# A change to a kernel

A Trainium2 kernel in raw Bass. Each change is traced through the code before it is run; then its result is given, and at the end why.

## The inputs

From the reference program:

~~~python
kernel_name = 'mk_seq_preln_d1_jaxref_r4_775e1c'
~~~

The reference program's inputs, by name, type and shape:

~~~text
L0_attn_x: float32 [16, 512, 256]
L0_attn_alpha: float32 []
L0_attn_Wq: float32 [256, 256]
L0_attn_bq: float32 [256]
L0_attn_Wk: float32 [256, 256]
L0_attn_bk: float32 [256]
L0_attn_Wv: float32 [256, 256]
L0_attn_bv: float32 [256]
L0_attn_W_o: float32 [16, 16, 16]
L0_attn_Wfc: float32 [256, 256]
L0_attn_bfc: float32 [256]
L0_ffn_W1: float32 [8, 256, 512]
L0_ffn_b1: float32 [8, 512]
L0_ffn_W3: float32 [8, 256, 512]
L0_ffn_b3: float32 [8, 512]
L0_ffn_W2: float32 [8, 512, 256]
L0_ffn_b2: float32 [8, 256]
L0_ffn_Wg: float32 [256, 8]
L0_ffn_bg: float32 [8]
L0_ffn_Wf: float32 [256, 256]
L0_ffn_bf: float32 [256]
~~~

## The kernel

This version passes the check below. Parts that the changes do not touch are left out, as marked.

~~~python
import numpy as np
import concourse.bass as bass
from concourse import mybir
from contextlib import ExitStack
F32 = mybir.dt.float32
F16 = mybir.dt.float16
BF16 = mybir.dt.bfloat16
I32 = mybir.dt.int32
U32 = mybir.dt.uint32
U16 = mybir.dt.uint16
ALU = mybir.AluOpType
ACT = mybir.ActivationFunctionType
AX = mybir.AxisListType
P = 128
B, S, D, H, HD = 16, 512, 256, 16, 16
MAX_W, MIN_W = 120, 24
HALF_MAX = MAX_W // 2
NT = S // P
NC = D // P
PAIRS = H // 2
Q = 64
NK = S // Q
ROUNDS = 2 * NK
WIN = Q + 2 * HALF_MAX
MAX_LEAD = 3
VALUE_LAG = 2
HELD = 6
EPS = 1e-5
NE, HID, TOPK = 8, 512, 2
FT = 256
# ... lines 31 to 35 left out
KC = HID // P
TOKENS = B * S
# ... lines 38 to 53 left out
N_MATS, MAT = 3, NC * HID
assert MAT == KC * D
def window(k):
    lo, hi = max(0, Q * k - HALF_MAX), min(S, Q * k + Q + HALF_MAX)
    return lo, hi, lo - (Q * k - HALF_MAX)
def exists(b):
    return 0 <= b < B
def wait(eng, sem, value):
    if value <= 0:
        return
    eng.wait_ge(sem, value)
def after(eng, sem, value):
# ... lines 66 to 82 stand in the diff
            if exists(i + ahead):
                order.append((stage, i + ahead, k))
    return {job: n for n, job in enumerate(order)}
JOBS = shared_bank_jobs()
def job(stage, b, k):
    n = JOBS[(stage, b, k)]
    return n % 2, n // 2, n // 2 + 1
def filled(eng, s_full, stage, b, k):
    if exists(b):
        bank, _, value = job(stage, b, k)
        eng.wait_ge(s_full[bank], value)
def taken(eng, s_free, stage, b, k):
    if exists(b):
        bank, _, value = job(stage, b, k)
        eng.wait_ge(s_free[bank], value)
def max_round(i, n):
    r = ROUNDS * (i + 1) + n + MAX_LEAD
    return r if MAX_LEAD <= r < ROUNDS * B else None
def value_round(i, n):
    r = ROUNDS * i + n - VALUE_LAG
    return r if 0 <= r < ROUNDS * B else None
def loaded_expert(i):
    return (i + 1) // 2 if i % 2 and 0 <= (i + 1) // 2 < NE else None
# ... lines 106 to 114 left out
def build_setup(nc, io, keep):
    with ExitStack() as ctx:
        def sb(name, shape, dt=F32):
            return ctx.enter_context(nc.sbuf_tensor(name, shape, dt))
        def sem(name):
            return ctx.enter_context(nc.semaphore(name))
# ... lines 121 to 128 left out
        last2 = sb("last2", [B, 2, D])
# ... lines 130 to 141 left out
        w2_t = [sb(f"w2_t{p}", [P, NC, HID]) for p in range(2)]
        w2f = [sb(f"w2f{p}", [P, KC, D]) for p in range(2)]
# ... lines 144 to 147 left out
        p_w2t = ctx.enter_context(nc.psum_tensor("p_w2t", [P, 2, NC, HID], F32))
        p_w2f = ctx.enter_context(nc.psum_tensor("p_w2f", [P, 2, KC, D], F32))
        s_w2 = [sem(f"s_w2in{p}") for p in range(2)]
        s_w2f = [sem(f"s_w2fst{p}") for p in range(2)]
        s_b2c = sem("s_b2c")
        s_b2, s_b2a, s_b2p, s_id, s_wt, s_wtc, s_wf, s_wfc, s_wcc, s_bias = (
            sem(n) for n in ("s_b2", "s_b2a", "s_b2p", "s_id", "s_wt", "s_wtc", "s_wfp", "s_wfc", "s_wcc", "s_bias"))
        s_ld, s_wo, s_wz, s_mag, s_all, s_iota, s_exp, s_exped, s_wc, s_flu = (
            sem(n) for n in ("s_ld", "s_wo", "s_wz", "s_mag", "s_all", "s_iota", "s_exp", "s_exped", "s_wc", "s_flu"))
# ... lines 157 to 159 left out
        def _(sp):
# ... lines 161 to 166 left out
            for k, n in enumerate(("bq", "bk")):
# ... lines 168 to 170 left out
            for n, dst in (("bfc", keep["bfc_row"]), ("bf", keep["bf_row"])):
                sp.dma_start(dst[:], io[n].rearrange("(a n) -> a n", a=1).to_broadcast([P, D])).then_inc(s_ld, 16)
            sp.dma_start(keep["bg_row"][:], io["bg"].rearrange("(a n) -> a n", a=1).to_broadcast([P, 8])).then_inc(s_ld, 16)
            sp.dma_start(keep["wg"][:], io["Wg"].rearrange("(c p) n -> p c n", p=P)).then_inc(s_ld, 16)
            sp.dma_start(last2[:], io["x"][:, S - 2:S, :]).then_inc(s_ld, 16)
            sp.dma_start(alpha[:], io["alpha"].to_broadcast([P, 1])).then_inc(s_ld, 16)
            for k in range(2):
                sp.dma_start(first2[:, k:k + 1], io["x"][0:1, S - 2 + k, 0:1].to_broadcast([P, 1])).then_inc(s_ld, 16)
            for k, n in enumerate(("b1", "b3")):
                sp.dma_start(keep["b13"][:, k, :, :], io[n].rearrange("e (m p) -> p e m", p=P), allow_slow_non_contiguous=True).then_inc(s_ld, 16)
            sp.wait_ge(s_wz, 1)
            for h in range(H):
                p0, e, half, seg = HD * (h % PAIRS), h % 2, h // 2 % 2, h // 4 % 2
                c0 = 32 * (2 * e + seg) + HD * half
                sp.dma_start(wo_blocks[p0:p0 + HD, h // PAIRS, c0:c0 + HD],
# ... lines 186 to 189 left out
        def _(pool):
# ... lines 191 to 194 left out
            nc.gpsimd.memset(keep["half"][:], 0.5)
# ... lines 196 to 216 left out
        def _(act):
# ... lines 218 to 230 left out
            for e in range(NE):
# ... lines 232 to 236 left out
                nc.scalar.activation(w2f[e % 2][:], p_w2f[:, e % 2], ACT.Copy).then_inc(s_wfc, 1)
                act.wait_ge(s_wfc, e + 1)
                act.dma_start(io["w2f"][e], w2f[e % 2][:].rearrange("p c d -> p (c d)")).then_inc(s_w2f[e % 2], 16)
# ... lines 240 to 253 left out
            def transposes(e):
                pe.wait_ge(s_w2[e % 2], 16 * (e // 2 + 1))
                for c in range(NC):
                    for k in range(KC):
                        last = nc.tensor.transpose(p_w2t[:, e % 2, c, P * k:P * k + P], w2[e % 2][:, k, P * c:P * c + P], keep["ident"][:])
                last.then_inc(s_wt, 1)
# ... lines 260 to 286 left out
        def _(dve):
# ... lines 288 to 323 left out
            nc.vector.tensor_scalar(dist[Q:P, :], dist[Q:P, :], float(Q), None, ALU.add)
# ... lines 325 to 335 left out
            nc.vector.tensor_scalar(sg[:, 3:4], fluct_all[:], 1.0 / (B * D), None, ALU.mult)
# ... lines 337 to 363 left out
            nc.vector.scalar_tensor_tensor(keep["unscale"][:, 3:4], mag_pow[:, M_BQ:M_BQ + 1], 1.0 / float(np.sqrt(HD)),
                                           mag_pow[:, M_BK:M_BK + 1], ALU.mult, ALU.mult)
            for k, n in enumerate(("q", "k", "v")):
                nc.vector.tensor_scalar(keep[f"w{n}_hi"][:], w_in[n][:], mag_inv[:, k:k + 1], None, ALU.mult)
            dve.drain()
            for k, n in enumerate(("q", "k", "v")):
# ... lines 370 to 384 left out
def build_attention(nc, io, keep):
    with ExitStack() as ctx:
# ... lines 387 to 390 left out
        def sem(name):
            return ctx.enter_context(nc.semaphore(name))
        xt = [sb(f"x_in{p}", [P, NT, D]) for p in range(HELD)]
        xn = sb("xn", [P, NT, D])
        x2 = sb("x2_sb", [P, NT, D])
        x2n = sb("x2n", [P, NT, D])
        rows = [sb(f"rows{p}", [P, NT, ROW], F16) for p in range(3)]
        xh = [sb(f"xh{p}", [P, NC, S], F16) for p in range(2)]
        xl = [sb(f"xl{p}", [P, NC, S], F16) for p in range(2)]
        qf = sb("qf", [P, 4, S])
        qk_hi = sb("qk_hi", [P, 4, S], F16)
        qk_lo = sb("qk_lo", [P, 4, S], F16)
        probs = [sb(f"probs{p}", [P, 4, WIN]) for p in range(3)]
        out_t = sb("out_t", [P, 2, S])
        att_t = sb("att_t", [P, S])
        sums = sb("sums", [P, 2, S // 32])
        att = sb("att", [P, NC, S])
        xt2 = sb("xt2", [P, NC, S])
        m_rows = sb("m_rows", [Q, P], F16)
# ... lines 410 to 425 left out
        qs, ks, v, mx = keep["qs"], keep["ks"], keep["v"], keep["mx"]
# ... lines 427 to 429 left out
        mags, w_pow = sb("mags", [P, NE, N_MATS]), sb("w_pow", [P, NE, N_MATS])
        bound = sb("bound", [P, 2, NE])
        s_tab, s_mags, s_fill = sem("s_tab"), sem("s_mags"), sem("s_fill_first")
        w_mat = sb("w_mat", [P, N_MATS, MAT])
        w_hi, w_lo = keep["w_first"]
        w_sum = sb("w_sum", [P, N_MATS])
        w_mag, w_all, w_inv = sb("w_mag", [P, N_MATS]), sb("w_all", [P, N_MATS]), sb("w_inv", [P, N_MATS])
        w_rows = sb("w_rows", [P, P, N_MATS])
        s_magw, s_magr, s_wsum = sem("s_magw"), sem("s_magr"), sem("s_wsum")
        s_wld, s_wmag, s_wall, s_winv, s_whi, s_wlo, s_wst = (
            sem(n) for n in ("s_wld", "s_wmag", "s_wall", "s_winv", "s_whi", "s_wlo", "s_wst"))
        p_max = pb("p_max", [P, 2, 512])
        p_exp = pb("p_exp", [P, 2, 512])
# ... lines 443 to 451 stand in the diff
        s_lg, s_ge, s_ch, s_xo = sem("s_lg"), sem("s_ge"), sem("s_ch"), sem("s_xo")
        s_mv1, s_rs1, s_xn = sem("s_mv1"), sem("s_rs1"), sem("s_xn")
        s_mv2, s_rs2, s_x2n = sem("s_mv2"), sem("s_rs2"), sem("s_x2n")
        s_full = [sem(f"s_full{p}") for p in range(2)]
        s_free = [sem(f"s_free{p}") for p in range(2)]
        s_xh, s_qk = sem("s_xh"), sem("s_qk")
        s_sc, s_mx = sem("s_sc"), sem("s_mx")
        s_st, s_pr, s_pv = sem("s_st"), sem("s_pr"), sem("s_pv")
        s_placed, s_noted = sem("s_placed"), sem("s_noted")
# ... lines 461 to 468 stand in the diff
        def _(sp):
            def after_round(i, n):
                if exists(i):
# ... lines 472 to 550 stand in the diff
            def rstd(var, rs):
                return nc.gpsimd.tensor_tensor(rs[:], var[:], keep["neg_half"][:], ALU.pow)
            def norm(b):
                pool.wait_ge(s_mv1, b + 1)
                wait(pool, s_xn, b)
                rstd(var1, rs1)
                pool.drain()
                nc.gpsimd.tensor_tensor(shift1[:], less1[:], rs1[:], ALU.mult).then_inc(s_rs1, 1)
            def split_qk(b, k):
                taken(pool, s_free, "QK", b, k)
                nc.gpsimd.tensor_tensor(qk_lo[:, k, :], qf[:, k, :], qk_hi[:, k, :], ALU.subtract).then_inc(s_qk, 1)
            def note(b):
# ... lines 563 to 568 left out
                nc.gpsimd.tensor_scalar(keep["token"][:], keep["token"][:], float(S), 0.0, ALU.add, ALU.add)
# ... lines 570 to 582 left out
            def all_magnitudes(e):
                pool.wait_ge(s_wsum, e + 1)
                nc.gpsimd.tensor_tensor(w_all[:], w_sum[:], keep["half"][:], ALU.pow).then_inc(s_wall, 1)
            def low_weights(e, k):
                pool.wait_ge(s_whi, 3 * e + k + 1)
                nc.gpsimd.tensor_tensor(w_lo[:, k, :], w_mat[:, k, :], w_hi[:, k, :], ALU.subtract).then_inc(s_wlo, 1)
            def residual_bias(b):
                pool.wait_ge(s_xn, b + 1)
                nc.gpsimd.tensor_tensor(xt[b % HELD][:], xt[b % HELD][:], keep["bfc_row"][:, None, :].to_broadcast([P, NT, D]), ALU.add).then_inc(s_res, 1)
            def second_norm(b):
                pool.wait_ge(s_mv2, b + 1)
                rstd(var2, rs2).then_inc(s_rs2, 1)
# ... lines 595 to 608 stand in the diff
                    all_magnitudes(split_expert(i))
                if stored_expert(i) is not None:
# ... lines 611 to 630 stand in the diff
                    for j in range(TOPK):
                        scatter(i - 2, j)
                if split_expert(i) is not None:
                    low_weights(split_expert(i), 0)
                    low_weights(split_expert(i), 1)
            for p in range(3):
                pool.wait_ge(s_scat[p], 16 * TOPK * NT * len(range(p, B, 3)))
        @block.scalar
        def _(act):
            def norm(b):
                act.wait_ge(s_rs1, b + 1)
                filled(act, s_full, "T", b - 1, 1)
                for t in range(NT):
                    last = nc.scalar.activation(xn[:, t, :], xt[b % HELD][:, t, :], ACT.Identity, bias=shift1[:, t:t + 1], scale=rs1[:, t:t + 1])
                last.then_inc(s_xn, 1)
            def transposed_hi(b, c):
                if c == 0:
                    filled(act, s_full, "V", b - 2, 1)
                bank, _, full = job("T", b, c)
                act.wait_ge(s_full[bank], full)
# ... lines 651 to 658 stand in the diff
                nc.scalar.activation(qk_hi[:, k, :], p_sh[:, bank, :], ACT.Identity, bias=keep["qk_bias"][:, k:k + 1],
                                     scale=unscale[:, k // 2:k // 2 + 1]).then_inc(s_free[bank], 1)
            def scaled_values(b, k):
                if k == 0:
                    wait(act, s_pv, ROUNDS * (b - 2))
                bank, _, full = job("V", b, k)
                act.wait_ge(s_full[bank], full)
                nc.scalar.activation(v[b % 3][:, 4 * k:4 * k + 4, :, 0:HD].rearrange("p j u d -> p (j u) d"),
                                     p_sh[:, bank, :].rearrange("p (n d) -> p n d", d=HD), ACT.Copy, scale=unscale[:, 2:3]).then_inc(s_free[bank], 1)
            def exps(b, n):
                r = ROUNDS * b + n
                lo, hi, _ = window(n % NK)
                act.wait_ge(s_st, r + 1)
                wait(act, s_pv, r - 2)
# ... lines 673 to 675 left out
            def maxima(b):
                bank, _, full = job("M", b, 0)
                act.wait_ge(s_full[bank], full)
                wait(act, s_mrow, 16 * MROW_DMAS * b)
                nc.scalar.activation(m_rows[:], p_sh[0:Q, bank, 0:P], ACT.Copy, scale=-1.0 / M_SCALE).then_inc(s_free[bank], 1)
            def gate_operand(b, c):
                bank, _, full = job("G", b, c)
                act.wait_ge(s_full[bank], full)
                nc.scalar.activation(xt2[:, c, :], p_sh[:, bank, :], ACT.Copy).then_inc(s_free[bank], 1)
            def high_rows(b):
                act.wait_ge(s_x2n, b + 1)
                wait(act, s_scat[b % 3], 128 * (b // 3))
                nc.scalar.activation(rows[b % 3][:, :, 0:D], x2n[:], ACT.Copy).then_inc(s_hi2, 1)
# ... lines 689 to 699 stand in the diff
                    act.dma_start(mag_dram[e], w_mag[:]).then_inc(s_magw, 16)
                else:
                    act.wait_ge(s_magw, 16 * e + 16)
                    wait(act, s_wsum, e)
# ... lines 704 to 711 stand in the diff
                if k == 0:
                    act.wait_ge(s_winv, e + 1)
                nc.scalar.activation(w_mat[:, k, :], w_mat[:, k, :], ACT.Copy, scale=w_inv[:, k:k + 1])
                act.drain()
                nc.scalar.activation(w_hi[:, k, :], w_mat[:, k, :], ACT.Copy).then_inc(s_whi, 1)
# ... lines 717 to 744 stand in the diff
                    if exists(i - 1):
                        if n in (10, 11):
                            gate_operand(i - 1, n - 10)
# ... lines 748 to 755 stand in the diff
                        if n in (0, 2):
                            spread_magnitudes(split_expert(i), n // 2)
                        if n in (10, 13, 14):
                            scaled_weights(split_expert(i), (10, 13, 14).index(n))
        @block.vector
        def _(dve):
# ... lines 762 to 772 left out
            def normalise(dst, x, mv, rs):
                for t in range(NT):
                    last = nc.vector.tensor_scalar(dst[:, t, :], x[:, t, :], mv[:, t, 0:1], rs[:, t:t + 1], ALU.subtract, ALU.mult)
                return last
            def first_stats(b):
                dve.drain()
                for t in range(NT):
                    nc.vector.bn_aggr(mv1[:, t, :], st1[:, t, :])
                dve.drain()
                wait(dve, s_rs1, b)
# ... lines 783 to 789 stand in the diff
                dve.wait_ge(s_xh, 2 * b + c + 1)
                nc.vector.tensor_tensor(xl[b % 2][:, c, :], p_sh[:, bank, :], xh[b % 2][:, c, :],
                                        ALU.subtract).then_inc(s_free[bank], 1)
# ... lines 793 to 804 left out
            def row_max(r):
                b, gk, k = r // ROUNDS, r % ROUNDS // NK, r % NK
                lo, hi, _ = window(k)
                if r % ROUNDS == 0:
                    filled(dve, s_full, "M", b - 2, 0)
                dve.wait_ge(s_sc, r + 1)
                maxes = mx[:, b % 2, 0:Q].rearrange("p (e s k) -> p e s k", e=2, k=NK)[:, :, 2 * gk:2 * gk + 2, k]
                nc.vector.tensor_reduce(out=maxes, in_=p_max[:, :, 0:2 * WIN].rearrange("p e (s w) -> p e s w", s=2)[:, :, :, 0:hi - lo],
                                        axis=AX.X, op=ALU.max).then_inc(s_mx, 1)
            def take_out(b, gk):
                if gk == 0:
                    filled(dve, s_full, "D", b - 1, 1)
                dve.wait_ge(s_pv, ROUNDS * b + NK * gk + NK)
                for half in range(2):
                    nc.vector.transpose(out_t[:, half, :], p_out[:, half, :]).then_inc(s_taken, 1)
            def divide(b, gk):
                dve.drain()
                blocks = out_t[:].rearrange("p h (c r) -> p h c r", r=32)
                nc.vector.reciprocal(sums[:], blocks[:, :, :, HD])
                dve.drain()
                nc.vector.tensor_tensor(att_t[:].rearrange("p (c h d) -> p h c d", h=2, d=HD), blocks[:, :, :, 0:HD],
                                        sums[:, :, :, None].to_broadcast([P, 2, S // 32, HD]), ALU.mult)
                dve.drain()
                nc.vector.transpose(att[:, gk, :], att_t[:]).then_inc(s_att, 1)
# ... lines 829 to 835 stand in the diff
                                        xt[b % HELD][:, 2 * k:2 * k + 2, :], ALU.add).then_inc(s_free[bank], 1)
            def second_norm(b):
                dve.wait_ge(s_rs2, b + 1)
                filled(dve, s_full, "G", b - 1, 1)
                wait(dve, s_lo2, b)
                normalise(x2n, x2, mv2, rs2).then_inc(s_x2n, 1)
            def residual_out(b):
                dve.drain()
                nc.vector.tensor_tensor(x2[:], x2[:], keep["bf_row"][:, None, :].to_broadcast([P, NT, D]), ALU.add).then_inc(s_xo, 1)
            def logits(b):
                bank, _, full = job("G", b, 2)
# ... lines 847 to 860 left out
            def choose(b, j):
                dve.drain()
                if j == 0:
                    wait(dve, s_noted, b)
# ... lines 865 to 878 left out
            def place(b):
                bank, _, full = job("R", b, 0)
# ... lines 881 to 890 left out
                wait(dve, s_scat[b % 3], 128 * (b // 3))
# ... lines 892 to 914 left out
            def expert_scales():
# ... lines 916 to 934 left out
                nc.vector.tensor_tensor(keep["undo"][:], keep["undo13"][:, 0, :], keep["undo13"][:, 1, :], ALU.mult)
                nc.vector.tensor_tensor(keep["b13"][:, 0], keep["b13"][:, 0], over_parts(keep["undo13"][:, 1, :]), ALU.mult)
# ... lines 937 to 947 stand in the diff
                row_max(r)
            for i in STEPS:
                for n in range(ROUNDS):
# ... lines 951 to 959 stand in the diff
                        if n in (3, 4):
                            choose(i - 2, n - 3)
                    if exists(i - 1):
# ... lines 963 to 968 left out
                        if n == 7:
                            dve.drain()
                            part_stats(x2, st2, range(NT))
# ... lines 972 to 1000 left out
        def _(pe):
            def shared(stage, b, k):
                bank, free, _ = job(stage, b, k)
                wait(pe, s_free[bank], free)
                return bank
            def transposes(stage, b, c, src, ready):
                bank = shared(stage, b, c)
                if c == 0:
                    pe.wait_ge(ready, b + 1)
                for t in range(NT):
                    last = nc.tensor.transpose(p_sh[:, bank, P * t:P * t + P], src[:, t, P * c:P * c + P], keep["ident"][:])
                last.then_inc(s_full[bank], 1)
            def project(b, k):
                n, m = "qk"[k // 2], k % 2
                bank = shared("QK", b, k)
                if k == 0:
                    for c in range(NC):
                        taken(pe, s_free, "T", b, c)
                terms = [(keep[f"w{n}_hi"], xh), (keep[f"w{n}_hi"], xl), (keep[f"w{n}_lo"], xh)]
                for j, (w, x) in enumerate(terms):
                    for c in range(NC):
                        last = nc.tensor.matmul(p_sh[:, bank, :], w[:, c, P * m:P * m + P], x[b % 2][:, c, :],
                                                start=(j == 0 and c == 0), stop=(j == 2 and c == NC - 1))
                last.then_inc(s_full[bank], 1)
            def values(b, k):
                terms = [(xh, keep["wv_hi"]), (xh, keep["wv_lo"]), (xl, keep["wv_hi"])]
                bank = shared("V", b, k)
                for j in range(4):
                    q0 = Q * (4 * k + j)
                    for term, (x, w) in enumerate(terms):
                        for c in range(NC):
                            for half in range(2):
                                last = nc.tensor.matmul(p_sh[Q * half:Q * half + Q, bank, P * j:P * j + P], x[b % 2][:, c, q0:q0 + Q],
                                                        w[:, c, P * half:P * half + P], start=(term == 0 and c == 0),
                                                        stop=(term == 2 and c == NC - 1), tile_position=(0, Q * half), skip_group_check=True)
                last.then_inc(s_full[bank], 1)
            def masked_scores(scores, n, left, right, depth):
                gk, k = n // NK, n % NK
                lo, hi, off = window(k)
                for e in range(2):
                    for half in range(2):
                        out = scores[Q * half:Q * half + Q, e, 0:2 * WIN].rearrange("p (s w) -> p s w", s=2)[:, :, 0:hi - lo]
                        nc.tensor.matmul(out, keep["ident_bf"][Q * e:Q * e + Q, Q * e:Q * e + Q],
                                         keep["mask"][Q * e:Q * e + Q, None, off:off + hi - lo].to_broadcast([Q, 2, hi - lo]), start=True,
                                         stop=False, tile_position=(Q * e, Q * half), skip_group_check=True)
# ... lines 1046 to 1052 stand in the diff
                return last
            def score_for_max(r):
                b, n = r // ROUNDS, r % ROUNDS
                if n % NK == 0:
                    pe.wait_ge(s_stack[n // NK][b % 2], 16 * STACK_DMAS * (b // 2 + 1))
                wait(pe, s_mx, r)
                masked_scores(p_max, n, qs[b % 2], ks[b % 2], 3 * HD).then_inc(s_sc, 1)
            def score_for_exp(b, n):
                if n == 0:
                    pe.wait_ge(s_mrow, 16 * MROW_DMAS * (b + 1))
                wait(pe, s_pr, ROUNDS * b + n)
                masked_scores(p_exp, n, ks[b % 2], qs[b % 2], 3 * HD + 1).then_inc(s_st, 1)
            def weigh_values(r):
                b, gk, k = r // ROUNDS, r % ROUNDS // NK, r % NK
                lo, hi, _ = window(k)
                if r % ROUNDS == 0:
                    for j in range(2):
                        taken(pe, s_free, "V", b, j)
                if k == 0:
                    wait(pe, s_taken, 2 * (2 * b + gk))
                pe.wait_ge(s_pr, r + 1)
                for g in range(4):
                    for half in range(2):
                        rows_of = slice(Q * half, Q * half + Q)
                        last = nc.tensor.matmul(p_out[32 * g:32 * g + 32, half, lo:hi], v[b % 3][rows_of, k, 4 * gk + g, :],
                                                probs[r % 3][rows_of, g, 0:hi - lo], start=(k == 0), stop=(k == NK - 1),
                                                tile_position=(Q * half, 32 * g), skip_group_check=True)
                last.then_inc(s_pv, 1)
            def transpose_max(b):
                bank = shared("M", b, 0)
# ... lines 1083 to 1093 left out
            def gate_logits(b):
                bank = shared("G", b, 2)
                for c in range(NC):
                    taken(pe, s_free, "G", b, c)
# ... lines 1098 to 1102 left out
            def rank(b):
                bank = shared("R", b, 0)
# ... lines 1105 to 1107 left out
                    nc.tensor.matmul(p_sh[:, bank, NT * NE:NT * NE + NE], keep["ones_bf"][:], chosen[:, t, :], start=(t == 0), stop=(t == NT - 1))
                for shift in range(1, NT):
                    nc.tensor.matmul(p_sh[:, bank, NE * shift:NE * NT], keep["ones_bf"][:], flat[:, 0:NE * (NT - shift)], start=(shift == 1), stop=False,
# ... lines 1111 to 1121 stand in the diff
                for n in range(ROUNDS):
                    r = max_round(i, n)
                    if r is not None:
                        score_for_max(r)
                    if exists(i):
                        score_for_exp(i, n)
# ... lines 1128 to 1143 stand in the diff
                        if n in (10, 11):
                            transposes("G", i - 1, n - 10, x2n, s_x2n)
                        if n == 14:
# ... lines 1147 to 1149 left out
def build_kept(nc, ctx):
    def sb(name, shape, dt=F32):
        return ctx.enter_context(nc.sbuf_tensor(name, shape, dt))
    keep = {"ident": sb("ident", [P, P]), "ident_h": sb("ident_h", [P, P], F16), "bf_row": sb("bf_row", [P, D]),
            "runs": sb("runs", [P, NE]), "expert_row": sb("expert_row", [P, NE])}
    return keep
def build_attention_kept(nc, ctx, keep):
    def sb(name, shape, dt=F32):
        return ctx.enter_context(nc.sbuf_tensor(name, shape, dt))
    for n in ("q", "k", "v"):
        keep[f"w{n}_hi"] = sb(f"w{n}_hi", [P, NC, D], F16)
        keep[f"w{n}_lo"] = sb(f"w{n}_lo", [P, NC, D], F16)
# ... lines 1162 to 1172 left out
    keep["half"] = sb("half", [P, N_MATS])
    keep["unscale"] = sb("unscale", [P, 4])
    keep["qk_bias"] = sb("qk_bias", [P, 2 * NC])
    keep["qs"] = [sb(f"qs{p}", [P, PAIRS, S], F16) for p in range(2)]
    keep["ks"] = [sb(f"ks{p}", [P, PAIRS, S], F16) for p in range(2)]
    keep["v"] = [sb(f"v{p}", [P, NK, H // 2, 2 * HD]) for p in range(3)]
    keep["mx"] = sb("mx", [P, 2, P])
def build_experts(nc, io, kept):
    with ExitStack() as ctx:
# ... lines 1182 to 1185 left out
        def sem(name):
            return ctx.enter_context(nc.semaphore(name))
        w = [kept["w_first"]] + [[sb(f"w_{n}{e}", [P, N_MATS, MAT], F16) for n in ("hi", "lo")] for e in range(1, NE)]
# ... lines 1189 to 1191 left out
        xt = sb("xt_parts", [P, 2, NC, FT], F16)
# ... lines 1193 to 1195 left out
        h = [sb(f"h_{n}", [P, KC, FT], F16) for n in ("hi", "lo")]
# ... lines 1197 to 1200 left out
        s_w = [sem(f"s_w{e}") for e in range(NE)]
        s_fill, s_rows, s_words, s_tc = sem("s_fill"), sem("s_rows"), sem("s_words"), sem("s_tc")
        s_h, s_t1, s_p, s_silu, s_lo = (sem(n) for n in ("s_h13", "s_t1", "s_prod", "s_silu", "s_hlo"))
        s_r, s_y, s_yw, s_tick = sem("s_result"), sem("s_y"), sem("s_yw"), sem("s_tick")
        s_sc = [sem(f"s_ysc{b}") for b in range(NB)]
# ... lines 1206 to 1223 left out
        def _(sp):
            def weights(e):
                for part in range(2):
                    sp.dma_start(w[e][part][:], io["w_split"][e, part].rearrange("p (k c) -> p k c", k=N_MATS)).then_inc(s_w[e], 16)
# ... lines 1228 to 1244 left out
        def _(pe):
            def hidden(e, p, m):
# ... lines 1247 to 1250 left out
                for k in range(2):
                    for n, (a, x) in enumerate(((0, 0), (0, 1), (1, 0))):
                        for c in range(NC):
                            last = nc.tensor.matmul(p_h[:, m % KC, k, :], w[e][a][:, k, HID * c + P * m:HID * c + P * m + P], xt[:, x, c, :],
                                                    start=(n == 0 and c == 0), stop=(n == 2 and c == NC - 1))
                last.then_inc(s_h, 1)
            def result(e, g, m):
# ... lines 1258 to 1261 left out
                for b in range(NB):
                    for n, (a, v) in enumerate(((0, 0), (0, 1), (1, 0))):
# ... lines 1264 to 1326 left out
        def _(dve):
            def copy_columns(g):
                dve.wait_ge(s_rows, 32 * g + 32)
                after(dve, s_h, KC * g)
                nc.vector.tensor_copy(xt[:], columns[:].bitcast(F16)).then_inc(s_tc, 1)
# ... lines 1332 to 1400 left out
def build_program(nc, io):
    io = dict(io)
    io["routed"] = nc.dram_tensor("routed", [NE * REGION, ROW], U16, kind="Internal").ap()
    io["w2f"] = nc.dram_tensor("w2f_scratch", [NE, P, MAT], F32, kind="Internal").ap()
    io["w_split"] = nc.dram_tensor("w_split", [NE, 2, P, N_MATS * MAT], F16, kind="Internal").ap()
    io["w_mags"] = nc.dram_tensor("w_mags", [NE, P, N_MATS], F32, kind="Internal").ap()
# ... lines 1407 to 1418 left out
def kernel(**inputs):
# ... lines 1420 to 1424 left out
    arrays, io = {}, {}
    for name, given in _INS.items():
# ... lines 1427 to 1438 left out
        io[name] = nc.dram_tensor(f"in_{name}", a.shape, _mybir.dt.from_np(a.dtype), kind="ExternalInput").ap()
    io["out"] = nc.dram_tensor("out_0", [B, S, D], _mybir.dt.float32, kind="ExternalOutput").ap()
# ... lines 1441 to 1443 left out
~~~

## The check

Each version is built for the chip and then run in the instruction-level simulator with its race detector on. The run must end, and the outputs must be finite and agree with the reference within bounds. A version can fail by a data race, a semaphore race, a deadlock, NaN or inf, wrong values, a read of memory that it has not written, or a refusal by the build. The simulator fills memory that was never written with NaN and refuses most reads of bytes that still belong to an earlier tile.

## Change 1, to the kernel above

~~~diff
--- before.py
+++ after.py
@@ -66,17 +66,19 @@
     if isinstance(value, int) and value <= 0:
         return
     eng.wait_ge(sem, value)
-LEAD_BATCHES = 2
+LEAD_BATCHES = 1
 FIRST_STEP, LAST_STEP = -1, B + 1
 PROMPT = B - 3
-JOB_SLOTS = {0: ("V", 1, 0), 1: ("V", 1, 1), 2: ("T", 3, 0), 3: ("T", 3, 1), 4: ("D", -1, 0), 5: ("D", -1, 1), 6: ("QK", 3, 0),
-             7: ("R", -2, 0), 9: ("QK", 3, 1), 10: ("G", -1, 0), 11: ("G", -1, 1), 12: ("QK", 3, 2), 13: ("M", 1, 0),
-             14: ("G", -1, 2), 15: ("QK", 3, 3)}
+QK_ORDER = (0, 2, 1, 3)
+QK_SLOTS = (3, 6, 9, 12)
+JOB_SLOTS = {0: ("T", 2, 0), 1: ("T", 2, 1), 2: ("V", 1, 0), 3: ("QK", 2, 0), 4: ("D", -1, 0), 5: ("D", -1, 1), 6: ("QK", 2, 2),
+             7: ("R", -2, 0), 8: ("V", 1, 1), 9: ("QK", 2, 1), 10: ("G", -1, 0), 11: ("G", -1, 1), 12: ("QK", 2, 3), 13: ("M", 1, 0),
+             14: ("G", -1, 2)}
 def shared_bank_jobs():
     order = []
     for b in range(LEAD_BATCHES):
         order.extend(("T", b, c) for c in range(NC))
-        order.extend(("QK", b, k) for k in range(4))
+        order.extend(("QK", b, k) for k in QK_ORDER)
     for i in range(FIRST_STEP, LAST_STEP + 1):
         for n in sorted(JOB_SLOTS):
             stage, ahead, k = JOB_SLOTS[n]
@@ -443,9 +445,7 @@
         p_out = pb("p_out", [P, 2, 512])
         p_sh = pb("p_sh", [P, 2, 512])
         mag_dram = nc.dram_tensor("mag_dram", [NE, P, N_MATS], F32, kind="Internal").ap()
-        qk_dram = nc.dram_tensor("qk_dram", [2, 2, NC, 2, 3, Q, S], F16, kind="Internal").ap()
         s_x = [sem(f"s_x{p}") for p in range(2)]
-        s_stage = [sem(f"s_stage{w}") for w in range(2)]
         s_stack = [[sem(f"s_stack{gk}{p}") for p in range(2)] for gk in range(2)]
         s_mrow = sem("s_mrow")
         s_x2st, s_scat = sem("s_x2st"), [sem(f"s_scat{p}") for p in range(3)]
@@ -461,8 +461,8 @@
         s_att, s_res, s_hi2, s_lo2 = sem("s_att"), sem("s_res"), sem("s_hi2"), sem("s_lo2")
         s_taken = sem("s_taken")
         block = ctx.enter_context(nc.Block())
-        STACK_DMAS, STAGE_DMAS = 4, 6
-        MROW_DMAS = 4
+        STACK_DMAS = 12
+        MROW_DMAS = 8
         HALF = PAIRS // 2
         STEPS = range(FIRST_STEP, LAST_STEP + 1)
         @block.sync
@@ -472,79 +472,72 @@
                     sp.wait_ge(s_st, ROUNDS * i + n + 1)
             def load_x(b):
                 taken(sp, s_free, "D", b - HELD, 1)
-                sp.dma_start(xt[b % HELD][:], io["x"][b].rearrange("(t p) d -> p t d", p=P)).then_inc(s_x[b % 2], 16)
-            def stage(b, w):
-                sp.wait_ge(s_qk, 4 * b + 2 * w + 2)
-                for term, src in enumerate(((qk_hi, qk_lo, qk_hi), (qk_hi, qk_hi, qk_lo))[w]):
-                    for e in range(2):
-                        sp.dma_start(qk_dram[b % 2, w, :, e, term].rearrange("g p s -> p g s"),
-                                     src[Q * e:Q * e + Q, 2 * w:2 * w + 2, :]).then_inc(s_stage[w], 16)
+                for t in range(NT):
+                    sp.dma_start(xt[b % HELD][:, t, :], io["x"][b, P * t:P * t + P, :]).then_inc(s_x[b % 2], 16)
             def stack(b, gk, w):
                 dst = (qs, ks)[w][b % 2]
                 wait(sp, s_st, ROUNDS * (b - 2) + NK * gk + NK)
-                sp.wait_ge(s_stage[w], 16 * STAGE_DMAS * (b + 1))
-                for e in range(2):
-                    src = qk_dram[b % 2, w, gk, e].rearrange("r (d h s) t -> (r d) h (s t)", d=HD, h=2)
-                    sp.dma_start(dst[Q * e:Q * e + 3 * HD, :, :].rearrange("p (h g s) t -> p g h (s t)", h=2, g=2)[:, gk],
-                                 src).then_inc(s_stack[gk][b % 2], 16)
+                sp.wait_ge(s_qk, 4 * b + 2 * gk + w + 1)
+                for term, src in enumerate(((qk_hi, qk_lo, qk_hi), (qk_hi, qk_hi, qk_lo))[w]):
+                    for e in range(2):
+                        p0 = Q * e + HD * term
+                        sp.dma_start(dst[p0:p0 + HD, HALF * gk:HALF * gk + HALF, :],
+                                     src[Q * e:Q * e + Q, 2 * w + gk, :]).then_inc(s_stack[gk][b % 2], 16)
             def store_high_weights(e):
-                sp.wait_ge(s_whi, 3 * e + 3)
-                sp.dma_start(io["w_split"][e, 0], w_hi[:].rearrange("p k c -> p (k c)")).then_inc(s_wst, 16)
+                for k in range(N_MATS):
+                    sp.wait_ge(s_whi, 3 * e + k + 1)
+                    sp.dma_start(io["w_split"][e, 0][:, MAT * k:MAT * k + MAT], w_hi[:, k, :]).then_inc(s_wst, 16)
                 sp.dma_start(io["w_mags"][e], w_all[:]).then_inc(s_wst, 16)
             def store_low_weights(e):
-                sp.wait_ge(s_wlo, 3 * e + 3)
-                sp.dma_start(io["w_split"][e, 1], w_lo[:].rearrange("p k c -> p (k c)")).then_inc(s_wst, 16)
+                for k in range(N_MATS):
+                    sp.wait_ge(s_wlo, 3 * e + k + 1)
+                    sp.dma_start(io["w_split"][e, 1][:, MAT * k:MAT * k + MAT], w_lo[:, k, :]).then_inc(s_wst, 16)
             def store_max(b):
                 taken(sp, s_free, "M", b, 0)
                 for e in range(2):
                     p0 = Q * e + 3 * HD
-                    for half in range(2):
-                        sp.dma_start(qs[b % 2][p0:p0 + 1, HALF * half:HALF * half + HALF, :].rearrange("a g (k q) -> a (g k) q", q=Q),
-                                     m_rows[Q // 2 * e:Q // 2 * e + Q // 2, Q * half:Q * half + Q]).then_inc(s_mrow, 16)
+                    for gk in range(2):
+                        for half in range(2):
+                            pair, row = HALF * gk + 2 * half, Q // 2 * e + 2 * NK * gk
+                            sp.dma_start(qs[b % 2][p0:p0 + 1, pair:pair + 2, :].rearrange("a s (k q) -> a (s k) q", q=Q),
+                                         m_rows[row:row + 2 * NK, Q * half:Q * half + Q]).then_inc(s_mrow, 16)
             def store(b):
                 sp.wait_ge(s_xo, b + 1)
-                sp.dma_start(io["out"][b].rearrange("(t p) d -> p t d", p=P), x2[:]).then_inc(s_x2st, 16)
-            load_x(0)
-            load_x(1)
-            for b in range(LEAD_BATCHES):
-                stage(b, 0)
-                load_x(b + 2)
-                stage(b, 1)
-                for gk in range(2):
+                for t in range(NT):
+                    sp.dma_start(io["out"][b, P * t:P * t + P, :], x2[:, t, :]).then_inc(s_x2st, 16)
+            for b in range(4):
+                load_x(b)
+            for gk in range(2):
+                for w in range(2):
+                    stack(0, gk, w)
+            for i in STEPS:
+                if 1 <= i + 1 < B and i > FIRST_STEP:
                     for w in range(2):
-                        stack(b, gk, w)
-            for i in STEPS:
-                if 2 <= i + 1 < B:
-                    stack(i + 1, 1, 0)
-                    after_round(i, 1)
-                    stack(i + 1, 1, 1)
+                        stack(i + 1, 1, w)
                 if stored_expert(i) is not None:
+                    after_round(i, 2)
                     store_high_weights(stored_expert(i))
-                if exists(i + 2) and i > FIRST_STEP:
-                    after_round(i, 2)
-                    stage(i + 2, 1)
                 if exists(i + 5):
                     after_round(i, 4)
                     load_x(i + 5)
                 if stored_expert(i) is not None:
+                    after_round(i, 5)
                     store_low_weights(stored_expert(i))
-                if exists(i + 2) and i > FIRST_STEP:
+                if 1 <= i + 2 < B:
                     for w in range(2):
                         stack(i + 2, 0, w)
-                if exists(i + 3):
-                    stage(i + 3, 0)
+                if exists(i - 1):
+                    store(i - 1)
                 if exists(i + 1):
                     store_max(i + 1)
-                if exists(i - 1):
-                    store(i - 1)
                 if i == B - 1:
-                    sp.wait_ge(s_wst, 48 * NE)
+                    sp.wait_ge(s_wst, 16 * (2 * N_MATS + 1) * NE)
                     for part in range(2):
                         sp.dma_start(keep["w_first"][part][:], io["w_split"][0, part].rearrange("p (k c) -> p k c", k=N_MATS)).then_inc(s_mags, 16)
                     sp.dma_start(mags[:], io["w_mags"].rearrange("e p k -> p e k")).then_inc(s_mags, 16)
             sp.wait_ge(s_tab, 1)
             fill(nc, sp, io, keep, 0, s_fill)
-            sp.wait_ge(s_x2st, 16 * B)
+            sp.wait_ge(s_x2st, 16 * NT * B)
             sp.wait_ge(s_fill, 16 * FILLS)
         @block.gpsimd
         def _(pool):
@@ -595,14 +588,12 @@
             def low_rows(b):
                 pool.wait_ge(s_hi2, b + 1)
                 nc.gpsimd.tensor_tensor(rows[b % 3][:, :, D:2 * D], x2n[:], rows[b % 3][:, :, 0:D], ALU.subtract).then_inc(s_lo2, 1)
-            for b in range(LEAD_BATCHES):
-                norm(b)
-                for k in range(4):
-                    split_qk(b, k)
+            norm(0)
+            norm(1)
+            for k in QK_ORDER:
+                split_qk(0, k)
             norm(2)
             for i in STEPS:
-                if exists(i + 2) and i > FIRST_STEP:
-                    split_qk(i + 2, 3)
                 if exists(i - 2):
                     low_rows(i - 2)
                 if split_expert(i) is not None:
@@ -611,20 +602,21 @@
                     low_weights(stored_expert(i), 2)
                 if exists(i - 3) and i - 3 < PROMPT:
                     scatter(i - 3, 0)
-                if exists(i + 3):
-                    split_qk(i + 3, 0)
+                if exists(i + 2):
+                    split_qk(i + 2, 0)
+                    split_qk(i + 2, 2)
                 if exists(i - 1):
                     second_norm(i - 1)
                 if exists(i - 2):
                     note(i - 2)
                 if exists(i):
                     residual_bias(i)
-                if exists(i + 3):
-                    split_qk(i + 3, 1)
+                if exists(i + 2):
+                    split_qk(i + 2, 1)
                 if exists(i + 4):
                     norm(i + 4)
-                if exists(i + 3):
-                    split_qk(i + 3, 2)
+                if exists(i + 2):
+                    split_qk(i + 2, 3)
                 if exists(i - 3) and i - 3 < PROMPT:
                     scatter(i - 3, 1)
                 if exists(i - 2) and i - 2 >= PROMPT:
@@ -651,8 +643,9 @@
                 nc.scalar.activation(xh[b % 2][:, c, :], p_sh[:, bank, :], ACT.Copy).then_inc(s_xh, 1)
             def scaled_qk(b, k):
                 bank, _, full = job("QK", b, k)
-                wait(act, s_qk, 4 * b + k - 3)
-                wait(act, s_stage[k // 2], 16 * STAGE_DMAS * b)
+                wait(act, s_qk, 4 * b + QK_ORDER.index(k) - 3)
+                if b:
+                    act.wait_ge(s_stack[k % 2][(b - 1) % 2], 16 * STACK_DMAS * ((b - 1) // 2 + 1))
                 act.wait_ge(s_full[bank], full)
                 nc.scalar.activation(qf[:, k, :], p_sh[:, bank, :], ACT.Identity, bias=keep["qk_bias"][:, k:k + 1],
                                      scale=unscale[:, k // 2:k // 2 + 1])
@@ -689,11 +682,11 @@
             def load_weights(e, k):
                 if k == 0:
                     wait(act, s_wlo, 3 * e)
-                if k < 2:
-                    act.dma_start(w_mat[:, k, :].rearrange("p (c h) -> p c h", c=NC),
-                                  io[("W1", "W3")[k]][e].rearrange("(c p) h -> p c h", p=P)).then_inc(s_wld, 16)
-                else:
-                    act.dma_start(w_mat[:, k, :], io["w2f"][e]).then_inc(s_wld, 16)
+                for c in range(NC):
+                    if k < 2:
+                        act.dma_start(w_mat[:, k, HID * c:HID * c + HID], io[("W1", "W3")[k]][e, P * c:P * c + P, :]).then_inc(s_wld, 16)
+                    else:
+                        act.dma_start(w_mat[:, k, HID * c:HID * c + HID], io["w2f"][e, :, HID * c:HID * c + HID]).then_inc(s_wld, 16)
             def spread_magnitudes(e, k):
                 if k == 0:
                     act.wait_ge(s_wmag, 3 * e + 3)
@@ -704,8 +697,8 @@
                     act.dma_start(w_rows[:], mag_dram[e].rearrange("(a q) k -> a q k", a=1).to_broadcast([P, P, N_MATS])).then_inc(s_magr, 16)
             def squares(e, k):
                 if k == 0:
-                    act.wait_ge(s_wld, 48 * e + 48)
-                    wait(act, s_wst, 48 * e)
+                    act.wait_ge(s_wld, 96 * e + 96)
+                    wait(act, s_wst, 16 * (2 * N_MATS + 1) * e)
                 nc.scalar.activation(w_hi[:, k, :], w_mat[:, k, :], ACT.Square, accum_out=w_mag[:, k:k + 1]).then_inc(s_wmag, 1)
             def scaled_weights(e, k):
                 act.drain()
@@ -717,28 +710,28 @@
             def gate_exp(b):
                 act.wait_ge(s_lg, b + 1)
                 nc.scalar.activation(ge[:], lg[:], ACT.Exp).then_inc(s_ge, 1)
-            for b in range(LEAD_BATCHES):
-                norm(b)
-                for c in range(NC):
-                    transposed_hi(b, c)
-                for k in range(4):
-                    scaled_qk(b, k)
+            norm(0)
+            for c in range(NC):
+                transposed_hi(0, c)
+            for k in QK_ORDER:
+                scaled_qk(0, k)
+            norm(1)
             for i in STEPS:
                 for n in range(ROUNDS):
                     if exists(i):
                         exps(i, n)
-                    if exists(i + 3) and n == 0:
+                    if exists(i + 3) and n == 13:
                         norm(i + 3)
                     if exists(i + 1):
-                        if n in (0, 1):
-                            scaled_values(i + 1, n)
+                        if n in (2, 8):
+                            scaled_values(i + 1, n // 8)
                         if n == 13:
                             maxima(i + 1)
-                    if exists(i + 3):
-                        if n in (2, 3):
-                            transposed_hi(i + 3, n - 2)
-                        if n in (6, 9, 12, 15):
-                            scaled_qk(i + 3, n // 3 - 2)
+                    if exists(i + 2):
+                        if n in (0, 1):
+                            transposed_hi(i + 2, n)
+                        if n in QK_SLOTS:
+                            scaled_qk(i + 2, QK_ORDER[QK_SLOTS.index(n)])
                     if exists(i - 2):
                         if n == 1:
                             gate_exp(i - 2)
@@ -748,8 +741,8 @@
                         if n == 11:
                             high_rows(i - 1)
                     if loaded_expert(i) is not None:
-                        if n in (8, 9, 10):
-                            load_weights(loaded_expert(i), n - 8)
+                        if n in (4, 6, 10):
+                            load_weights(loaded_expert(i), (4, 6, 10).index(n))
                         if n in (13, 14, 15):
                             squares(loaded_expert(i), n - 13)
                     if split_expert(i) is not None:
@@ -783,7 +776,7 @@
                 nc.vector.tensor_scalar(less1[:], mv1[:, :, 0], -1.0, None, ALU.mult)
                 nc.vector.tensor_scalar(var1[:], mv1[:, :, 1], EPS, X_SCALE ** -2, ALU.add, ALU.mult).then_inc(s_mv1, 1)
             def norm_part_stats(b, tiles):
-                dve.wait_ge(s_x[b % 2], 16 * (b // 2 + 1))
+                dve.wait_ge(s_x[b % 2], 16 * NT * (b // 2 + 1))
                 part_stats(xt[b % HELD], st1, tiles)
             def transposed_lo(b, c):
                 bank, _, _ = job("T", b, c)
@@ -829,7 +822,7 @@
             def residual(b, k):
                 if k == 0:
                     dve.wait_ge(s_res, b + 1)
-                    wait(dve, s_x2st, 16 * b)
+                    wait(dve, s_x2st, 16 * NT * b)
                 bank, _, full = job("D", b, k)
                 dve.wait_ge(s_full[bank], full)
                 nc.vector.tensor_tensor(x2[:, 2 * k:2 * k + 2, :], p_sh[:, bank, :].rearrange("p (t d) -> p t d", t=2),
@@ -937,11 +930,11 @@
                 nc.vector.reciprocal(keep["redo3"][:], keep["undo13"][:, 1, :])
                 dve.drain()
                 nc.vector.tensor_tensor(keep["b13"][:, 1], keep["b13"][:, 1], over_parts(keep["redo3"]), ALU.mult)
-            for b in range(LEAD_BATCHES):
+            for b in range(2):
                 norm_part_stats(b, range(NT))
                 first_stats(b)
-                for c in range(NC):
-                    transposed_lo(b, c)
+            for c in range(NC):
+                transposed_lo(0, c)
             norm_part_stats(2, range(NT))
             first_stats(2)
             for r in range(MAX_LEAD):
@@ -951,9 +944,9 @@
                     r = max_round(i, n)
                     if r is not None:
                         row_max(r)
-                    if exists(i + 3):
-                        if n in (3, 4):
-                            transposed_lo(i + 3, n - 3)
+                    if exists(i + 2):
+                        if n in (1, 2):
+                            transposed_lo(i + 2, n - 1)
                     if exists(i - 2):
                         if n == 2:
                             softmax_gates(i - 2)
@@ -1046,7 +1039,7 @@
                 for s in range(2):
                     for e in range(2):
                         for half in range(2):
-                            pr, rows_of = HALF * half + 2 * gk + s, slice(Q * e, Q * e + depth)
+                            pr, rows_of = HALF * gk + 2 * half + s, slice(Q * e, Q * e + depth)
                             last = nc.tensor.matmul(scores[Q * half:Q * half + Q, e, WIN * s:WIN * s + hi - lo],
                                                     left[rows_of, pr, Q * k:Q * k + Q], right[rows_of, pr, lo:hi], start=False, stop=True,
                                                     tile_position=(Q * e, Q * half), skip_group_check=True)
@@ -1111,11 +1104,10 @@
                                      skip_group_check=True)
                 nc.tensor.matmul(p_sh[:, bank, 0:NT * NE], keep["before_bf"][:], flat, start=False, stop=True,
                                  skip_group_check=True).then_inc(s_full[bank], 1)
-            for b in range(LEAD_BATCHES):
-                for c in range(NC):
-                    transposes("T", b, c, xn, s_xn)
-                for k in range(4):
-                    project(b, k)
+            for c in range(NC):
+                transposes("T", 0, c, xn, s_xn)
+            for k in QK_ORDER:
+                project(0, k)
             for r in range(MAX_LEAD):
                 score_for_max(r)
             for i in STEPS:
@@ -1128,16 +1120,16 @@
                     r = value_round(i, n)
                     if r is not None:
                         weigh_values(r)
+                    if exists(i + 2):
+                        if n in (0, 1):
+                            transposes("T", i + 2, n, xn, s_xn)
+                        if n in QK_SLOTS:
+                            project(i + 2, QK_ORDER[QK_SLOTS.index(n)])
                     if exists(i + 1):
-                        if n in (0, 1):
-                            values(i + 1, n)
+                        if n in (2, 8):
+                            values(i + 1, n // 8)
                         if n == 13:
                             transpose_max(i + 1)
-                    if exists(i + 3):
-                        if n in (2, 3):
-                            transposes("T", i + 3, n - 2, xn, s_xn)
-                        if n in (6, 9, 12, 15):
-                            project(i + 3, n // 3 - 2)
                     if exists(i - 1):
                         if n in (4, 5):
                             output(i - 1, n - 4)
~~~

### Trace

1. Hunks in order.
- Job table: `LEAD_BATCHES` 2→1. T and QK are placed two batches ahead, QK order is 0,2,1,3, V is at slots 2 and 8.
- `qk_dram` and `s_stage` go.
- Counts: `STACK_DMAS` 12, `MROW_DMAS` 8.
- SP: `load_x` becomes four DMAs on `s_x[b % 2]`. `stack` is SBUF to SBUF. Weight stores, `store_max` and `store` are split. The prologue and loop are reordered.
- Pool: prologue and split order.
- ACT: `scaled_qk` waits, `load_weights` in halves, counts 96 and 112, norm at n=13.
- DVE: `16 * NT` waits, `transposed_lo` at n=1,2.
- PE: `pr` index, prologue, slots.

2. Do the counts agree?
- A stack has w 2 × term 3 × e 2 = 12 DMAs.
- Maxima have e 2 × gk 2 × half 2 = 8.
- Weight stores have 3+1+3 = 7 per expert, so 112, and `16 * (2 * N_MATS + 1)` is 112.
- Weight loads are 3×2 = 6, so 96.
- `s_x2st` gains 64 per batch and `residual` waits for `16 * NT * b`.
- `s_x` gains 64 per load, and `16 * NT * (b // 2 + 1)` matches.

3. Does the job table match PE's issue order?
- The lead is T(0,0), T(0,1), then QK(0) as 0,2,1,3, and PE issues the same.
- Step -1 gives n0 T(1,0), n1 T(1,1), n2 V(0,0), n3 QK(1,0), n6 QK(1,2), n8 V(0,1), n9 QK(1,1), n12 QK(1,3), n13 M(0).
- Each n holds one job, so the moved PE blocks cannot swap two.
- At step 13, T and QK reach batch 15. At step 14 V reaches 15. Nothing is missing.

4. Does the head layout survive?
- The old staging read partitions as `(d h s)`, so p = 4d+2h+s.
- The new DMA flattens [64,512] into [16,4,512], so d = p//4 and pair = 4gk + p%4.
- `pr = HALF * gk + 2 * half + s` reads exactly that pair.
- The terms land at Q·e+16·term, in rows 0..47. The operands (hi,lo,hi) and (hi,hi,lo) are unchanged.
- Element counts are equal. Differing ranks already occur in the maxima copy, [1,32,64] from [32,64]. Partitions step through dim 0 on each side, as the DMA page requires.

5. Do the maxima rows agree?
- `row_max` stores at 32e + 8(2gk+s) + k.
- The new row start is 32e+16gk, with 16 rows for s and k. The destination is pairs 4gk+2half and the next one.
- For e=1, gk=1, half=1: rows 48..63 go to pairs 6 and 7, and `pr` gives 6+s. They match.

6. Does a stack read finished splits, and is its source kept?
- `s_qk` must reach 4b+2gk+w+1. For b=1 that is 5 (k=0), 6 (k=2), 7 (k=1), 8 (k=3), the order in which Pool splits.
- ACT overwrites `qk_hi[:, k]` of b after `s_stack[k % 2][(b - 1) % 2]` reaches 192·((b-1)//2+1). For b=1 that is 192 on stack 0. For b=2 it is 192 on stack 1, for b=3 384 on stack 0.
- `stack(b+1)` on the same semaphore waits for splits of b+1, after ACT has passed that wait. Its increments cannot meet it.
- `qf` is guarded by `4 * b + QK_ORDER.index(k) - 3`. Pool writes `qk_lo` only after ACT freed the bank, behind the same stack wait.

7. Are `qs` and `ks` still being read when a stack overwrites them?
- `stack(b,0)` waits for `s_st` 16(b-2)+8 and `stack(b,1)` for 16(b-2)+16.
- With the new `pr`, rounds n<8 read only pairs 0..3 and the others pairs 4..7, so the wait covers its half. The maximum scores of b-2 precede its exponent scores on PE.

8. Deadlock in the new schedule?
- At step i n=13 PE needs `stack(i+2,0)`. Its splits follow slots 3 and 6, and SP issues it after rounds 4 and 5.
- At step i+1 n=5, r=16(i+2)+8 needs `stack(i+2,1)`, issued at that step's start. Its last split stands behind Pool `norm(i+4)`, which waits for `s_xn` i+4 from ACT at step i n=13. ACT needs `s_rs1` i+4 from Pool step i-1.
- At i=-1: Pool norm(3) waits for ACT norm(2), which needs Pool norm(2) from the prologue. No circle.
- PE slot 2 needs T(i+2,0) freed by DVE at n=1, and slot 3 needs T(i+2,1) freed at n=2. Both precede the need.
- `store(i-1)` now stands before `store_max(i+1)`. The call of `residual_out` is left out, so its round cannot be placed.

9. `xh`, `xl`, `xn` reuse.
- `transposed_hi(b,0)` waits for V(b-2,1) filled, which at b=i+2 is slot 8 of step i-1. DVE writes `xl` behind `s_xh`.
- `xn` for b waits for T(b-1,1) filled. Pool's `wait(pool, s_xn, b)` protects `rs1` and `shift1`.
- `v[b % 3]` keeps `s_pv` 16(b-2), past the readers of b-3.

10. Weights.
- ACT loads k=0 after `s_wlo` 3e. k=1,2 follow on ACT's queue, so all three splits of the previous expert are done.
- Squares overwrite `w_hi` only after 112e on `s_wst`. The halves HID·c cover MAT=1024.
- The bodies of `split_expert` and `stored_expert` are left out.

11. Can `s_x` be met by the wrong load?
- `for b in range(4): load_x(b)` has no effective wait, since `taken` skips negative batches. Loads 0 and 2 both post to `s_x[0]`, up to 128, while DVE waits for 64. Loads 1 and 3 do the same on `s_x[1]`.
- The DMA page warns that two in-flight DMAs on one semaphore can fill each other's count. An engine ahead by one transfer could supply a fifth increment in place of a lagging engine's fourth.
- Previously load 2 followed `s_qk` 2, after batch 0's statistics. That ordering is gone.
- All sixteen transfers are equal [128,256] copies from one issuer, each engine's increments come in ring order, and load 1's four DMAs stand between load 0 and load 2. A mix needs one engine more than four transfers ahead.
- The suspicion stays open: ambiguous on paper, unlikely in an evenly timed run. Whether the detector objects is not settled by these lines.
- `load_x(4)` at step -1 adds a third load to `s_x[0]` behind only `s_qk` 4. It is the same question, later.

12. Weighing. Layout, counts, slot order, reuse waits and dependency chains close on printed lines. The riskiest new access is the direct stack out of `qk_hi` and `qk_lo`, closed by `act.wait_ge(s_stack[k % 2][(b - 1) % 2], ...)`. The one open fault is the shared `s_x` in the prologue. It would show as a semaphore race and depends on how strictly in-flight increments are judged. The forecast is a narrow pass, with that race as the main alternative.

Verdict before the run: it passes the check (chance of passing: 60 in 100).

### Result

The version failed with a semaphore race.

~~~text
SemaphoreRace: DVE (I-4130) waits for semaphore $138 s_x0 >= 64, which can be met by SP (I-487) (incremented it to 16), SP (I-488) (incremented it to 32), SP (I-489) (incremented it to 48), SP (I-490) (incremented it to 64) and also by SP (I-489) (incremented it to 48), SP (I-490) (incremented it to 64), SP (I-495) (incremented it to 80), SP (I-496) (incremented it to 96): on hardware the wait may pass after either.
~~~

## Trying a fix

Step 11 found it: the wait for `s_x0` >= 64 (I-4130) can count load 2's increments (I-495, I-496) in place of load 0's I-487 and I-488. A repair must give every load still in flight its own semaphore, so one per `xt` slot.

~~~diff
--- before.py
+++ after.py
@@ -446,5 +446,5 @@
         p_sh = pb("p_sh", [P, 2, 512])
         mag_dram = nc.dram_tensor("mag_dram", [NE, P, N_MATS], F32, kind="Internal").ap()
-        s_x = [sem(f"s_x{p}") for p in range(2)]
+        s_x = [sem(f"s_x{p}") for p in range(HELD)]
         s_stack = [[sem(f"s_stack{gk}{p}") for p in range(2)] for gk in range(2)]
         s_mrow = sem("s_mrow")
@@ -474,5 +474,5 @@
                 taken(sp, s_free, "D", b - HELD, 1)
                 for t in range(NT):
-                    sp.dma_start(xt[b % HELD][:, t, :], io["x"][b, P * t:P * t + P, :]).then_inc(s_x[b % 2], 16)
+                    sp.dma_start(xt[b % HELD][:, t, :], io["x"][b, P * t:P * t + P, :]).then_inc(s_x[b % HELD], 16)
             def stack(b, gk, w):
                 dst = (qs, ks)[w][b % 2]
@@ -777,5 +777,5 @@
                 nc.vector.tensor_scalar(var1[:], mv1[:, :, 1], EPS, X_SCALE ** -2, ALU.add, ALU.mult).then_inc(s_mv1, 1)
             def norm_part_stats(b, tiles):
-                dve.wait_ge(s_x[b % 2], 16 * NT * (b // 2 + 1))
+                dve.wait_ge(s_x[b % HELD], 16 * NT * (b // HELD + 1))
                 part_stats(xt[b % HELD], st1, tiles)
             def transposed_lo(b, c):
~~~

Loads 0 to 5 post to six semaphores, 64 each. Load b+6 first waits for `taken(sp, s_free, "D", b, 1)`, which DVE signals after its statistics wait for b, so a later increment cannot meet that wait. Four more semaphores stand against two removed with `s_stage`, a small risk to the total. The larger risk is another fault hidden by this early stop, perhaps around `store` before `store_max`; the printed counts and stack waits close, so a pass is likely. Chance of passing: 85 in 100.

The patched version passed the check.

The run confirms the cure under the check's race detector; the patched version was not run on a chip. No overlap and no part of the change is given up, and no wait is added. The cost is four more semaphores. "A repair must give every load still in flight its own semaphore" is too strong: SP waits on `s_mv1` for batch b before `load_x(b + 2)` would also order the increments, but it would give up issuing those loads early.

## Why change 1 failed

A wait for a count is safe from an uncounted increment if that increment is ordered after the wait or after the increments counted; here load 2's increments were ordered after neither. The Trainium skill's page "DMA: Bandwidth & Descriptors" gives the chip's side: engines finish independently, so each in-flight slot needs its own semaphore.

Before the change, in the prologue, `stage(b, 0)` stood before `load_x(b + 2)` and waited for a split of batch b, which follows DVE's `s_x` wait through `s_mv1` and `norm`.

A chip could be harmed (not run): `part_stats` could read tiles of `xt[0]` that have not landed.

The trace in hindsight. Step 11 found the place, the semaphore and the value, then discounted them as "unlikely in an evenly timed run". It assumed equal transfers and ring order would keep the engines together. Ring order holds within one engine only, and nothing orders DMAs across the 16 engines.

Its "An engine ahead by one transfer" is false, and its "more than four transfers ahead" holds but understates the gap. The fifth increment on `s_x0` is an engine's ninth transfer, after four of load 0 and four of load 1. A laggard lacking its fourth has finished at most three, so the gap is at least six. No gap size makes the wait sound.

Step 2 closed `s_x` on totals alone, which do not show whose increments make up the 64. Step 12 turned an open fault into a pass.

The step's remark on `load_x(4)` pointed at a real second place. Its wait for `s_qk` 4 follows batch 0's statistics but not batch 2's, so a wait added only before load 2 would have left it. The patched version covers both, since load 4 has its own semaphore.

To carry over. When a change drops a wait between DMA loads or issues more of them ahead, list the loads in flight on each semaphore before its first wait; if a later load's increments can help reach the value, even timing does not make the wait safe.
